# A change to a kernel

A Trainium2 kernel in raw Bass. Each change is traced through the code before it is run; then its result is given, and at the end why.

## The inputs

The reference program's inputs, by name, type and shape:

~~~text
x: float32 [4, 256, 128]
ctx_1024: float32 [4, 256, 128]
mask_1x1xSxS2_ik0: int32 [1, 1, 256, 256]
mask_BxS2_bk0: bool [4, 256]
L0_xattn_w_q: float32 [128, 128]
L0_xattn_b_q: float32 [128]
L0_xattn_w_k: float32 [128, 128]
L0_xattn_b_k: float32 [128]
L0_xattn_w_v: float32 [128, 128]
L0_xattn_b_v: float32 [128]
L0_xattn_w_o: float32 [128, 128]
L0_xattn_b_o: float32 [128]
L0_ffn_classifier_weight: float32 [40, 128]
L0_ffn_e_score_correction_bias: float32 [40]
L0_ffn_gate_up_proj: float32 [40, 128, 128]
L0_ffn_down_proj: float32 [32, 128, 64]
L1_xattn_Wq: float32 [128, 128]
L1_xattn_bq: float32 [128]
L1_xattn_Wk: float32 [128, 128]
L1_xattn_bk: float32 [128]
L1_xattn_Wo: float32 [128, 128]
L1_xattn_bo: float32 [128]
L1_ffn_scale: float32 [128]
L1_ffn_centroids: float32 [8, 128]
L1_ffn_up_w: float32 [8, 128, 512]
L1_ffn_down_w: float32 [8, 256, 128]
~~~

## The kernel

This version passes the check below. Parts that the changes do not touch are left out, as marked.

~~~python
import math
from contextlib import ExitStack
import numpy as np
import concourse.bass as bass
from concourse import mybir
F32 = mybir.dt.float32
F32R = mybir.dt.float32r
BF16 = mybir.dt.bfloat16
I32 = mybir.dt.int32
U8 = mybir.dt.uint8
ALU = mybir.AluOpType
ACT = mybir.ActivationFunctionType
AX = mybir.AxisListType
P = 128
B, S, D = 4, 256, 128
T = B * S
TILES = T // P
QT = S // P
H0, DK = 16, 8
PAIRS = H0 // 2
QUADS = H0 // 4
VW = DK + 1
E_ROUTED, E_ZERO, TOP_K, ROUTE_SCALE = 32, 8, 6, 2.5
E_ALL = E_ROUTED + E_ZERO
E1 = 8
UNITS = 16
CHUNK = UNITS * P
GROUPS, GT = 2, 512
MASKED = -float(2 ** 30)
W_PARTS = 3
NEG = -3.0e38
TAKEN = 3.0e38
LN_EPS, RMS_EPS = 1e-5, 1e-6
LAG = 3
A_SLOTS = B * PAIRS
B_START = PAIRS + LAG
SLOTS = A_SLOTS + B_START + 1
DOWN_LAG = 3
SM = {}
# ... lines 40 to 45 left out
SMALL = _at
SMALL_QK = SM["wv"][0]
ROW_BV, ROW_BO, ROW_BO1, ROW_EB = 0, D, 2 * D, 3 * D
ROWS = 3 * D + E_ALL
def misc_uses():
    uses = []
    for s in range(SLOTS):
        uses += [t for t in slot_tasks(s) if t[0] in MISC_READER]
    for stage in (0, 1):
        for g in range(GROUPS):
            for u in range(UNITS):
                uses += [t for t in unit_tasks(stage, g, u) if t[0] in MISC_READER]
    uses += [("final", GROUPS - 1)]
    return uses
MISC_READER = {
    "notfull": "dve", "xT": "act", "qproj": "dve", "kproj": "dve", "vproj": "dve", "maxT": "dve", "ctx0": "dve",
    "ctx1": "dve", "ctxT": "act", "oproj": "dve", "xT2": "dve", "logits": "dve", "wT": "dve", "yT": "dve",
    "k1proj": "act", "xT3": "act", "q1": "act", "s1": "act", "s1_": "act", "pT": "act", "pT_": "act", "pv1": "act",
    "oproj1": "dve", "xT4": "dve", "dist": "dve", "ohT": "dve", "final": "dve",
}
PREP = {"kproj": 3, "xT": 3, "qproj": 4, "vproj": 6}
TAIL = {"ctx0": 0, "ctx1": 0, "ctxT": 1, "oproj": 2, "norm": 3, "xT2": 4, "logits": 5, "route": 6, "wT": 7}
SECOND = {"yT": 3, "norm2": 4, "k1proj": 4, "xT3": 5, "q1": 6, "s1": 7, "s1_": 7, "pT": 8, "pT_": 8, "pv1": 9,
          "oproj1": 10, "norm3": 11, "xT4": 12, "dist": 13, "ohT": 14}
def slot_tasks(s):
    tasks = []
    if s == 0:
        return [("kproj", 0), ("xT", 0), ("notfull", 0), ("qproj", 0), ("kproj", 1), ("xT", 1), ("qproj", 1), ("vproj", 0)]
    if s == 3:
        tasks.append(("vproj", 1))
    for b in range(B):
        for name, at in PREP.items():
            first = 8 if b == B - 1 else 0
            if b > 1 and s == PAIRS * (b - 2) + at + first // 2 + (2 if b == B - 1 else 0):
                tasks.append((name, b))
        if s == PAIRS * (b + 1):
            tasks.append(("maxT", b))
        tasks += tail_tasks(s, b)
    return tasks
def tail_tasks(s, b):
    return [(name, b) for name, at in TAIL.items() if s == PAIRS * b + B_START + PAIRS + 1 + at]
def unit_tasks(stage, g, u):
    tasks = []
    if stage == 0 and g == 0:
        tasks += tail_tasks(SLOTS + u, B - 1)
    if (stage, g) in ((0, 1), (1, 0)):
        tasks += [(name, g ^ 1) for name, at in SECOND.items() if u == at]
    if stage == 1 and g == 1 and u == SECOND["yT"]:
        tasks.append(("final", 0))
    return tasks
def misc_index(task):
    return misc_uses().index(task)
def misc_reads(task):
    uses = misc_uses()
    k = uses.index(task)
    return sum(1 for t in uses[:k + 1] if MISC_READER[t[0]] == MISC_READER[task[0]])
def build(nc, x, ctx_t, ctx_tok, mask_q, mask_k, pad, small, rows, experts, ident, rope, sel, out):
    with ExitStack() as ctx:
        def sb(name, shape, dt=F32):
            return ctx.enter_context(nc.sbuf_tensor(name, shape, dt))
        def sem(name):
            return ctx.enter_context(nc.semaphore(name))
        psum = ctx.enter_context(nc.psum_tensor("psum", [P, 8, 512], F32))
        qk_scratch = nc.dram_tensor("qk_scratch", [B, 2, 2, 2, DK * PAIRS, S], F32, kind="Internal").ap()
# ... lines 110 to 119 left out
        id32 = sb("id32", [P, P])
# ... lines 121 to 123 left out
        ropet = sb("ropet", [P, 4, S])
        maskb = sb("maskb", [P, 2, QT, S], BF16)
        allmasked = sb("allmasked", [P, QT])
        iddiag = sb("iddiag", [P, QT, P])
        ones16 = iddiag[0:1, 0, 0:P // 2].bitcast(BF16)
        ones = sb("ones", [P, P])
        padneg = sb("padneg", [P, B, S], BF16)
        seln = sb("seln", [P, UNITS, P], BF16)
        ctxT = sb("ctxT", [P, T])
# ... lines 133 to 147 left out
        maskq_i = pvT[:, :, :].bitcast(I32).rearrange("p (m t) k -> p m t k", m=2)
# ... lines 149 to 160 left out
        rt_w = sb("rt_w", [P, QT, E_ALL])
        rt_ws = sb("rt_ws", [P, 2, QT, W_PARTS * E_ROUTED])
        rt_b = sb("rt_b", [P, QT, E_ROUTED], BF16)
        rt_r = sb("rt_r", [P, QT, E_ROUTED])
        rt_zw = sb("rt_zw", [P, QT])
        cls32 = xnT
        wT = sb("wT", [P, T], BF16)
        raw = sb("raw", [P, 2, CHUNK // 2])
# ... lines 169 to 189 left out
        in_x, in_x1, in_xrest, in_ctx0, in_ctx, in_qkw, in_small, in_ident, in_rope, in_ropek, in_mask, in_rows, in_pad, in_late = (
            sem(n) for n in ("in_x", "in_x1", "in_xrest", "in_ctx0", "in_ctx", "in_qkw", "in_small", "in_ident", "in_rope", "in_ropek",
                             "in_mask", "in_rows", "in_pad", "in_late"))
        ones_rows = sem("ones_rows")
        in_raw = [sem(f"in_raw{i}") for i in range(12)]
# ... lines 195 to 200 left out
        misc_full, misc_dve, misc_act = sem("misc_full"), sem("misc_dve"), sem("misc_act")
        consts_ready, masks_ready, norm_stats, normed = (sem(n) for n in ("consts_ready", "masks_ready", "norm_stats", "normed"))
        rot_ready, v_ready, maxes_read, maxrow_ready, ctxn_ready, neg_ready = (
            sem(n) for n in ("rot_ready", "v_ready", "maxes_read", "maxrow_ready", "ctxn_ready", "neg_ready"))
        x2_ready, xs_ready, ws_ready, wT_ready = (sem(n) for n in ("x2_ready", "xs_ready", "ws_ready", "wT_ready"))
        hidden_ready, up_read, nm1_ready, dve_consts, qk_ready, xf_ready, xlo_ready, routed, fin_ready, x4_ready = (
            sem(n) for n in ("hidden_ready", "up_read", "nm1_ready", "dve_consts", "qk_ready", "xf_ready", "xlo_ready",
                             "routed", "fin_ready", "x4_ready"))
        rstd_ready, qks_ready, pool_consts, wsplit, lo_ready, acc4_ready = (
            sem(n) for n in ("rstd_ready", "qks_ready", "pool_consts", "wsplit", "lo_ready", "acc4_ready"))
        exps_done, pv_evicted, act_exp_rt, silu_ready, hi_ready, y_evicted, exp1_done, whi_ready, xsq_done, qhi_ready = (
            sem(n) for n in ("exps_done", "pv_evicted", "act_exp_rt", "silu_ready", "hi_ready", "y_evicted",
                             "exp1_done", "whi_ready", "xsq_done", "qhi_ready"))
        scores_max, scores_exp, pv_done, gates_done, wb_done, y_done = (
            sem(n) for n in ("scores_max", "scores_exp", "pv_done", "gates_done", "wb_done", "y_done"))
        def hs(n):
            if n % 4 < 2:
                room = parts[:, 1024 * (n % 4):1024 * (n % 4 + 1)]
            elif n < 2 * UNITS:
                room = ws1[:, 2, n % 4 - 2, CHUNK // 2:CHUNK]
            else:
                room = ws0[:, 0, n % 4 - 2, 0:CHUNK // 2]
            return room.rearrange("p (l t) -> p l t", l=2)
        def small_w(name):
            return sm[:, SM[name][0]:SM[name][1]]
        def misc_bank(task):
            return psum[:, 6 + misc_index(task) % 2, :]
        BANK_PV = 4
        def a_bank(s):
            return 2 if s < B_START and s % 2 == 1 else 0
        def ln_index(kind, b):
            return LN_ORDER.index((kind, b))
        block = ctx.enter_context(nc.Block())
        LN_ORDER = [(0, 0), (0, 1)]
        for s in range(SLOTS):
# ... lines 236 to 247 left out
        def _(sp):
            def x_batches(lo, hi, signal):
                sp.dma_start(x_in[:, QT * lo:QT * hi, :],
                             x[S * lo:S * hi, :].rearrange("(t p) d -> p t d", p=P)).then_inc(signal, 16)
# ... lines 252 to 263 left out
            def late_loads():
                x_batches(2, B, in_xrest)
                sp.dma_start(sg[:, :, :], sel[:, 0:1024]).then_inc(in_late, 16)
                sp.dma_start(h32[:, :, :], sel[:, 1024:2048]).then_inc(in_late, 16)
                sp.dma_start(pad8, pad.to_broadcast([P, T])).then_inc(in_pad, 16)
                sp.dma_start(ctxk[:, :, :], ctx_tok.rearrange("(t p) d -> p t d", p=P)).then_inc(in_late, 16)
            def stack_batch(b):
                for t, written, done in ((1, scratch_k[b], 2 * b + 1), (0, scratch_q[b], 2 * b + 2)):
                    sp.wait_ge(qks_ready, done)
                    for r in range(2):
                        sp.dma_start(qk_scratch[b, r, t].rearrange("l c q -> c l q"),
                                     qks[64 * r:64 * (r + 1), b % 2, t, :, :].bitcast(F32)).then_inc(written, 16)
                    sp.wait_ge(written, 32)
                    if b >= 3 and t == 1:
                        sp.wait_ge(scores_exp, PAIRS * (b - 2))
                    for r in range(2):
                        src = qk_scratch[b, r, t].rearrange("l (d j) q -> l d (j q)", j=PAIRS)
                        dst = stacks[64 * r:64 * r + 32, t, b % 3, :, :].bitcast(F32).rearrange("c j q -> c (j q)")
                        if t == 0:
                            sp.dma_start(dst, src.unsqueeze(0).to_broadcast([2, 2, DK, PAIRS * S])).then_inc(stack_in[b], 16)
                        else:
                            for k in range(2):
                                sp.dma_start(dst[16 * k:16 * (k + 1), :],
                                             src[k].unsqueeze(0).to_broadcast([2, DK, PAIRS * S])).then_inc(stack_in[b], 16)
            def maxrow_batch(b):
                sp.wait_ge(maxrow_ready, b + 1)
                for r in range(2):
                    sp.dma_start(stacks[64 * r + 32:64 * r + 33, 0, b % 3, :, :].bitcast(F32),
                                 maxrow[PAIRS * r:PAIRS * (r + 1), b % 2, :].bitcast(F32)).then_inc(maxrow_in[b], 16)
            late_loads()
            for s in range(SLOTS):
                for name, b in slot_tasks(s):
                    if name == "kproj":
                        stack_batch(b)
                    if name == "maxT":
                        maxrow_batch(b)
            for g in range(GROUPS):
                sp.wait_ge(fin_ready, g + 1)
                sp.dma_start(out[GT * g:GT * (g + 1), :].rearrange("(t p) d -> p t d", p=P),
                             acc[:, 4 * g:4 * g + 4, :]).then_inc(out_done, 16)
            sp.wait_ge(out_done, 16 * GROUPS)
        @block.gpsimd
        def _(pool):
            own = [0]
            def then(ins):
                own[0] += 1
                ins.then_inc(pool_self, 1)
                pool.wait_ge(pool_self, own[0])
            nc.gpsimd.memset(half[:, :, :], -0.5)
            nc.gpsimd.memset(ones[:, :], 1.0)
            nc.gpsimd.memset(wT[:, :], 0.0).then_inc(pool_consts, 1)
            pool.wait_ge(pool_consts, 1)
            def ones_beside_keys(buffer):
                for r in range(2):
                    nc.gpsimd.memset(stacks[64 * r + 32:64 * r + 33, 1, buffer, :, :].bitcast(F32), 1.0).then_inc(ones_rows, 1)
                pool.wait_ge(ones_rows, 2 * (buffer + 1))
            ones_beside_keys(0)
            def inv_sqrt(n, at):
                pool.wait_ge(norm_stats, n + 1)
                then(nc.gpsimd.tensor_scalar_add(veps[:, at, :], mv[:, at, :, 1], LN_EPS))
                nc.gpsimd.tensor_tensor(rstd[:, at, :], veps[:, at, :], half[:, 0, :], ALU.pow).then_inc(rstd_ready, 1)
            def inv_sqrt_group(n, with_rms):
                pool.wait_ge(norm_stats, n + 1)
                then(nc.gpsimd.tensor_scalar_add(veps[:, :, :], mv[:, :, :, 1], LN_EPS))
                last = nc.gpsimd.tensor_tensor(rstd[:, :, :], veps[:, :, :], half[:, :, :], ALU.pow)
                if with_rms:
                    then(last)
                    then(nc.gpsimd.tensor_tensor(rms[:, 0, :, :], mv[:, :, :, 1], rstd[:, :, :], ALU.mult))
                    then(nc.gpsimd.tensor_tensor(rms[:, 0, :, :], rms[:, 0, :, :], rstd[:, :, :], ALU.mult))
                    then(nc.gpsimd.tensor_scalar_add(rms[:, 0, :, :], rms[:, 0, :, :], RMS_EPS))
                    then(nc.gpsimd.tensor_tensor(rms[:, 1, :, :], rms[:, 0, :, :], half[:, :, :], ALU.pow))
                    last = nc.gpsimd.tensor_tensor(rms[:, 2, :, :], rms[:, 1, :, :], rstd[:, :, :], ALU.mult)
                last.then_inc(rstd_ready, 1)
            def split_qk(b, t):
                pool.wait_ge(qhi_ready, 2 * b + 2 - t)
                nc.gpsimd.tensor_tensor(qks[:, b % 2, t, 1, :], qk[:, t, :], qks[:, b % 2, t, 0, :].bitcast(F32),
                                        ALU.subtract).then_inc(qks_ready, 1)
            def split_weights(i):
                c, q = i // 4, i % 4
                pool.wait_ge(whi_ready, i + 1)
                ws = (ws0 if c < 3 else ws1)[:, c % 3, :, 512 * q:512 * (q + 1)]
                src = raw[:, (i // 2) % 2, 512 * (q % 2):512 * (q % 2 + 1)]
                nc.gpsimd.tensor_tensor(ws[:, 1, :], src, ws[:, 0, :].bitcast(F32), ALU.subtract).then_inc(wsplit, 1)
            inv_sqrt(0, 0)
            inv_sqrt(1, 1)
            wi = 0
            for s in range(SLOTS):
                if s in (1, 2):
                    pool.wait_ge(qks_ready, 4)
                    ones_beside_keys(s)
                for name, b in slot_tasks(s):
                    if name in ("qproj", "kproj"):
                        split_qk(b, int(name == "kproj"))
                    if name == "vproj" and 2 <= b + 1 < B:
                        inv_sqrt(ln_index(0, b + 1), ln_index(0, b + 1) % 2)
                    if name == "oproj":
                        inv_sqrt(ln_index(1, b), ln_index(1, b) % 2)
                if s % 3 == 2 and wi < 12:
                    split_weights(wi)
                    wi += 1
            n_unit = 0
            for stage in (0, 1):
                for g in range(GROUPS):
                    for u in range(UNITS):
                        n = n_unit
                        for name, b in unit_tasks(stage, g, u):
                            if name == "oproj":
                                inv_sqrt(ln_index(1, b), ln_index(1, b) % 2)
                            if name == "yT":
                                inv_sqrt_group(ln_index(2, b), False)
                            if name == "oproj1":
                                inv_sqrt_group(ln_index(3, b), True)
                            if name == "dist":
                                for t in range(4):
                                    last = nc.gpsimd.tensor_scalar(xn[:, t // 2, t % 2, :], xres[:, t // 2, t % 2, :],
# ... lines 379 to 381 left out
                                nc.gpsimd.tensor_tensor(acc[:, 4 * b:4 * b + 4, :],
                                                        xres[:, :, :, :].rearrange("p a t d -> p (a t) d"),
                                                        xn[:, :, :, :].rearrange("p a t d -> p (a t) d"),
                                                        ALU.add).then_inc(acc4_ready, 1)
                        pool.wait_ge(hi_ready, n + 1)
                        nc.gpsimd.tensor_tensor(hs(n)[:, 1, :], h32[:, n % 2, :], hs(n)[:, 0, :].bitcast(F32),
                                                ALU.subtract).then_inc(lo_ready, 1)
                        if wi < 24 and n % 2 == 1 and (wi < 22 or n > 2 * UNITS + DOWN_LAG):
                            split_weights(wi)
# ... lines 391 to 393 left out
        def _(act):
            def unpack_selectors():
                act.wait_ge(in_late, 48)
                nc.scalar.copy(seln[:, 0:8, :], sg[:, :, :].rearrange("p a (b n) -> p (a b) n", n=P))
                nc.scalar.copy(seln[:, 8:16, :], h32[:, :, :].rearrange("p a (b n) -> p (a b) n", n=P)).then_inc(act_self, 1)
                act.wait_ge(act_self, 1)
            def split_weights(i):
                c, q = i // 4, i % 4
                if q % 2 == 0:
                    act.wait_ge(in_raw[i // 2], 16)
                if q % 2 == 0 and 4 <= i + 2 and i >= 2 and i // 2 + 1 < 12:
                    act.wait_ge(wsplit, i)
                    k = i // 2 + 1
                    nc.scalar.dma_start(raw[:, k % 2, :],
                                        experts[:, k // 2, 1024 * (k % 2):1024 * (k % 2 + 1)]).then_inc(in_raw[k], 16)
                if i == 12:
                    act.wait_ge(scores_exp, A_SLOTS)
                if i == 22:
                    act.wait_ge(y_done, 2 * UNITS)
                ws = (ws0 if c < 3 else ws1)[:, c % 3, :, 512 * q:512 * (q + 1)]
                src = raw[:, (i // 2) % 2, 512 * (q % 2):512 * (q % 2 + 1)]
                nc.scalar.copy(ws[:, 0, :], src).then_inc(whi_ready, 1)
            def evict(task, dst, src, bias=None):
                act.wait_ge(misc_full, misc_index(task) + 1)
                if bias is None:
                    nc.scalar.copy(dst, src).then_inc(misc_act, 1)
                else:
                    nc.scalar.activation(dst, src, ACT.Identity, bias=bias).then_inc(misc_act, 1)
            def misc_task(name, b):
                task = (name, b)
                m = misc_bank(task) if name in MISC_READER else None
                if name == "xT":
                    evict(task, xnT[:, b % 2, :], m[:, 0:S])
                    if b == 0:
                        for k in range(2):
                            nc.scalar.dma_start(raw[:, k, :], experts[:, 0, 1024 * k:1024 * (k + 1)]).then_inc(in_raw[k], 16)
                elif name in ("qproj", "kproj"):
                    t = int(name == "kproj")
                    act.wait_ge(qk_ready, 2 * b + 2 - t)
                    if b >= 2:
                        act.wait_ge((scratch_k if t else scratch_q)[b - 2], 32)
                    nc.scalar.copy(qks[:, b % 2, t, 0, :], qk[:, t, :]).then_inc(qhi_ready, 1)
                elif name == "ctxT":
                    evict(task, ctxnT[:, b % 2, :], m[:, 0:S])
                elif name == "logits":
                    act.wait_ge(neg_ready, b + 1)
                    for t in range(QT):
                        last = nc.scalar.activation(rt_e[:, t, :], rt_s[:, t, :], ACT.Exp,
                                                    bias=rt_neg[:, t:t + 1], accum_out=rt_sum[:, t:t + 1])
                    last.then_inc(act_exp_rt, 1)
                elif name == "k1proj":
                    evict(task, k1T[:, :, :].rearrange("p b k -> p (b k)"), m, small_w("bk1"))
                elif name == "xT3":
                    evict(task, xT3[:, :, :].rearrange("p b q -> p (b q)"), m)
                elif name == "q1":
                    evict(task, q1T[:, :, :].rearrange("p b q -> p (b q)"), m, small_w("bq1"))
                elif name in ("s1", "s1_"):
                    k = int(name == "s1_")
                    act.wait_ge(nm1_ready, 2 * b + k + 1)
                    for t in range(QT):
                        last = nc.scalar.activation(sm1[:, k, t, :], m[:, S * t:S * (t + 1)], ACT.Exp,
                                                    bias=nm1[:, k, t:t + 1], accum_out=sum1[:, k, t:t + 1])
                    last.then_inc(misc_act, 1)
                elif name in ("pT", "pT_"):
                    evict(task, pT1[:, int(name == "pT_"), :, :], m.rearrange("p (k q) -> p k q", k=QT))
                elif name == "pv1":
                    evict(task, q1T[:, :, :].rearrange("p b q -> p (b q)"), m)
                elif name == "xT4":
                    act.wait_ge(xf_ready, b + 1)
                    nc.scalar.copy(xs[:, 0, GT * b:GT * (b + 1)], cls32[:, :, :].rearrange("p a q -> p (a q)"))
                    nc.scalar.activation(xsq[:, :, :], cls32[:, :, :], ACT.Square).then_inc(xsq_done, 1)
            for s in range(SLOTS):
                t = s - B_START
                if 0 <= t < A_SLOTS:
                    act.wait_ge(scores_exp, t + 1)
                    if t >= 4:
                        act.wait_ge(pv_done, t - 3)
                    nc.scalar.activation(probs[:, t % 4, :, :, :],
                                         psum[:, 2:4, :].rearrange("p r (k q) -> p r k q", k=QT),
                                         ACT.Exp).then_inc(exps_done, 1)
                if t >= 4 and t % 4 == 0:
                    c = t // 4 - 1
                    act.wait_ge(pv_done, 4 * (c + 1))
                    if c == 0:
                        act.wait_ge(masks_ready, 1)
                    elif c % 2 == 0:
                        act.wait_ge(misc_full, misc_index(("ctx1", c // 2 - 1)) + 1)
                    nc.scalar.copy(pvT[:, 2 * (c % 2):2 * (c % 2) + 2, :],
                                   psum[:, BANK_PV + c % 2, :].rearrange("p (a q) -> p a q", a=2)).then_inc(pv_evicted, 1)
                for name, b in slot_tasks(s):
                    misc_task(name, b)
                if s == 5:
                    unpack_selectors()
                if s % 3 == 2 and s // 3 < 12:
                    split_weights(s // 3)
            def hidden_high(n):
                act.wait_ge(hidden_ready, n + 1)
                if n >= 4:
                    act.wait_ge(y_done, n - 3)
                nc.scalar.copy(hs(n)[:, 0, :], h32[:, n % 2, :]).then_inc(hi_ready, 1)
            wi = 12
            for n in range(4 * UNITS):
                stage, g, u = n // (2 * UNITS), (n // UNITS) % 2, n % UNITS
                act.wait_ge(gates_done, n + 1)
                if n >= 2:
                    act.wait_ge(hidden_ready, n - 1)
                nc.scalar.activation(sg[:, n % 2, :], psum[:, n % 2, :], ACT.Silu).then_inc(silu_ready, 1)
                if wi < 24 and n % 2 == 1 and (wi < 22 or n > 2 * UNITS + DOWN_LAG):
                    split_weights(wi)
# ... lines 503 to 505 left out
                if u == DOWN_LAG - 1 and n > UNITS:
                    k = n // UNITS - 1
                    act.wait_ge(y_done, UNITS * (k + 1))
                    if k >= 1:
                        act.wait_ge(misc_full, misc_index(("yT", k - 1) if k < 3 else ("final", 0)) + 1)
# ... lines 511 to 518 left out
        def _(dve):
            own = [0]
            def then(ins):
                own[0] += 1
                ins.then_inc(dve_self, 1)
                dve.wait_ge(dve_self, own[0])
            def norm_begin(at, src):
                for t in range(QT):
                    last = nc.vector.bn_stats(stats[:, at, t, :], src[:, t, :])
                then(last)
                for t in range(QT):
                    last = nc.vector.bn_aggr(mv[:, at, t, :], stats[:, at, t, :])
                last.then_inc(norm_stats, 1)
            def norm_begin_group(src):
                for t in range(4):
                    last = nc.vector.bn_stats(stats[:, t // 2, t % 2, :], src(t))
                then(last)
                for t in range(4):
                    last = nc.vector.bn_aggr(mv[:, t // 2, t % 2, :], stats[:, t // 2, t % 2, :])
                last.then_inc(norm_stats, 1)
            def norm_end(n, src):
                dve.wait_ge(rstd_ready, n + 1)
                for t in range(QT):
                    last = nc.vector.tensor_scalar(xn[:, n % 2, t, :], src[:, t, :], mv[:, n % 2, t, 0:1],
                                                   rstd[:, n % 2, t:t + 1], ALU.subtract, ALU.mult)
                last.then_inc(normed, 1)
# ... lines 545 to 549 left out
            nc.vector.memset(d_rep[:, :, :], NEG).then_inc(dve_consts, 1)
            dve.wait_ge(in_x, 16)
            norm_begin(0, x_in[:, 0:QT, :])
            dve.wait_ge(in_ident, 16)
            nc.vector.tensor_copy(id16[:, :], id32[:, :])
            norm_end(0, x_in[:, 0:QT, :])
            dve.wait_ge(in_mask, 32)
            then(nc.vector.tensor_scalar(maskb[:, :, :, :], maskq_i[:, :, :, :], 0.0, MASKED, ALU.is_equal, ALU.mult))
            then(nc.vector.tensor_reduce(allmasked[:, :], maskb[:, 0, :, :], AX.X, ALU.max))
            then(nc.vector.tensor_scalar(allmasked[:, :], allmasked[:, :], -1.0, None, ALU.is_gt))
            for t in range(QT):
                last = nc.vector.tensor_scalar(iddiag[:, t, :], id32[:, :], allmasked[:, t:t + 1], None, ALU.mult)
            last.then_inc(masks_ready, 1)
            dve.wait_ge(dve_consts, 1)
            def late_consts():
                dve.wait_ge(in_small, 16)
                nc.vector.tensor_scalar(c2[:, 0, :], small_w("cent"), 2.0, None, ALU.mult)
                nc.vector.scalar_tensor_tensor(c2[:, 1, :], small_w("cent"), -1.0, small_w("cent"), ALU.mult, ALU.mult)
                nc.vector.memset(ones16, 1.0).then_inc(consts_ready, 1)
                dve.wait_ge(in_rows, 16)
                dve.wait_ge(in_pad, 16)
                then(nc.vector.tensor_scalar(padneg[:, :, :], pad8.rearrange("p (b k) -> p b k", b=B), NEG, None,
                                             ALU.mult))
            def misc_task(name, b):
                task = (name, b)
                if name in MISC_READER:
                    m = misc_bank(task)
                    if MISC_READER[name] != "dve" and name not in ("s1", "s1_"):
                        return
                    dve.wait_ge(misc_full, misc_index(task) + 1)
                if name == "notfull":
                    dve.wait_ge(in_rope, 16)
                    for t in range(2):
                        last = nc.vector.tensor_tensor(ropet[:, t, :], ropet[:, t, :], m[:, 0:S], ALU.mult)
                    last.then_inc(misc_dve, 1)
                    dve.wait_ge(misc_dve, misc_reads(task))
                elif name in ("qproj", "kproj"):
                    t, names = (0, ("bq", "bqr")) if name == "qproj" else (1, ("bk", "bkr"))
                    nc.vector.scalar_tensor_tensor(rot[:, b % 2, t, 0, :], m[:, 0:S], small_w(names[0]),
                                                   ropet[:, 2 * t, :] if t else ropet[:, 0, :], ALU.add, ALU.mult)
                    nc.vector.scalar_tensor_tensor(rot[:, b % 2, t, 1, :], m[:, S:2 * S], small_w(names[1]),
                                                   ropet[:, 2 * t + 1, :] if t else ropet[:, 1, :], ALU.add,
                                                   ALU.mult).then_inc(misc_dve, 1)
                    dve.wait_ge(misc_dve, misc_reads(task))
                    if b >= 1:
                        dve.wait_ge(qks_ready, 2 * b - t)
                    nc.vector.tensor_tensor(qk[:, t, :], rot[:, b % 2, t, 0, :], rot[:, b % 2, t, 1, :],
                                            ALU.add).then_inc(qk_ready, 1)
                elif name == "vproj":
                    if b >= 3:
                        dve.wait_ge(pv_done, PAIRS * (b - 2))
                    for k in range(QT):
                        last = nc.vector.tensor_tensor(
# ... lines 603 to 634 left out
                elif name == "logits":
                    then(nc.vector.tensor_copy(rt_s[:, :, :], m[:, 0:64 * QT].rearrange("p (t e) -> p t e", t=QT)[:, :, 0:E_ALL]))
                    nc.vector.tensor_reduce(rt_neg[:, :], m[:, 0:64 * QT].rearrange("p (t e) -> p t e", t=QT)[:, :, 0:E_ALL],
                                            AX.X, ALU.max, negate=True).then_inc(misc_dve, 1)
                    dve.wait_ge(misc_dve, misc_reads(task))
                    nc.vector.memset(rt_zw[:, 1:2], 0.0).then_inc(neg_ready, 1)
                elif name == "route":
# ... lines 642 to 650 left out
                        last = nc.vector.max(rt_top[:, t, :], rt_sel[:, t, :])
                    then(last)
                    then(nc.vector.tensor_copy(rt_rep[:, :, 0:TOP_K], rt_top[:, :, 0:TOP_K]))
                    for t in range(QT):
                        last = nc.vector.match_replace(rt_mr[:, t, :], rt_rep[:, t, :], rt_sel[:, t, :], TAKEN)
                    then(last)
                    then(nc.vector.scalar_tensor_tensor(rt_w[:, :, :], rt_mr[:, :, 0:E_ALL], TAKEN, rt_s[:, :, :],
                                                        ALU.is_equal, ALU.mult))
                    then(nc.vector.tensor_scalar(rt_w[:, :, :], rt_w[:, :, :], ROUTE_SCALE, None, ALU.mult))
                    then(nc.vector.tensor_reduce(rt_zw[:, :], rt_w[:, :, E_ROUTED:E_ALL], AX.X, ALU.add))
                    for t in range(QT):
                        nc.vector.scalar_tensor_tensor(acc[:, 2 * b + t, :], xn[:, n % 2, t, :], rt_zw[:, t:t + 1],
                                                       xres[:, b % 2, t, :], ALU.mult, ALU.add)
                    left = rt_w[:, :, 0:E_ROUTED]
                    for i in range(W_PARTS):
                        part = rt_ws[:, b % 2, :, E_ROUTED * i:E_ROUTED * (i + 1)]
                        then(nc.vector.tensor_copy(rt_b[:, :, :], left))
                        if i < W_PARTS - 1:
                            nc.vector.tensor_copy(part, rt_b[:, :, :])
                            then(nc.vector.tensor_tensor(rt_r[:, :, :], left, rt_b[:, :, :], ALU.subtract))
                            left = rt_r[:, :, :]
                        else:
                            nc.vector.tensor_copy(part, rt_b[:, :, :]).then_inc(routed, 1)
                elif name == "wT":
                    if b == 0:
                        dve.wait_ge(pool_consts, 1)
                    nc.vector.tensor_copy(wT[0:W_PARTS * E_ROUTED, S * b:S * (b + 1)], m[0:W_PARTS * E_ROUTED, 0:S]).then_inc(misc_dve, 1)
                elif name == "ohT":
                    nc.vector.tensor_copy(wT[0:W_PARTS * E_ROUTED, GT * b:GT * (b + 1)], m[0:W_PARTS * E_ROUTED, :]).then_inc(misc_dve, 1)
                elif name == "yT":
                    nc.vector.tensor_tensor(acc[:, 4 * b:4 * b + 4, :], acc[:, 4 * b:4 * b + 4, :],
                                            m.rearrange("p (t d) -> p t d", t=4), ALU.add).then_inc(misc_dve, 1)
                    dve.wait_ge(misc_dve, misc_reads(task))
                    norm_begin_group(lambda t: acc[:, 4 * b + t, :])
                elif name == "norm2":
# ... lines 686 to 740 left out
                elif name == "final":
                    nc.vector.tensor_tensor(acc[:, 4 * b:4 * b + 4, :], acc[:, 4 * b:4 * b + 4, :],
                                            m.rearrange("p (t d) -> p t d", t=4), ALU.add).then_inc(misc_dve, 1)
                    dve.wait_ge(misc_dve, misc_reads(task))
                    nc.vector.memset(rt_zw[:, 1:2], 0.0).then_inc(fin_ready, 1)
            for s in range(SLOTS):
                if s < A_SLOTS:
                    b, j = s // PAIRS, s % PAIRS
                    if s == 0:
                        for task in slot_tasks(0):
                            if task == ("kproj", 0):
                                dve.wait_ge(in_qkw, 16)
                                dve.wait_ge(in_ropek, 16)
                            if task == ("kproj", 1):
                                dve.wait_ge(in_x1, 16)
                                norm_begin(1, x_in[:, QT:2 * QT, :])
                            if task == ("xT", 1):
                                norm_end(1, x_in[:, QT:2 * QT, :])
                            if task == ("vproj", 0):
                                dve.wait_ge(in_rows, 16)
                            misc_task(*task)
                    dve.wait_ge(scores_max, s + 1)
                    bank = a_bank(s)
                    nc.vector.tensor_reduce(negmax[:, b % 2, :, :].rearrange("p t (r j) -> p r t j", r=2)[:, :, :, j],
                                            psum[:, bank:bank + 2, :].rearrange("p r (t k) -> p r t k", t=QT), AX.X,
                                            ALU.max, negate=True).then_inc(maxes_read, 1)
                if s > 0:
                    for name, b in slot_tasks(s):
# ... lines 769 to 788 left out
        def _(pe):
            uses = misc_uses()
            def claim(task):
                k = uses.index(task)
                if k >= 2:
                    prev = uses[k - 2]
                    pe.wait_ge(misc_dve if MISC_READER[prev[0]] == "dve" else misc_act, misc_reads(prev))
                return misc_bank(task)
            def mm(o, w, r, start=True, stop=True):
                return nc.tensor.matmul(o, w, r, start=start, stop=stop, skip_group_check=True)
            def split3(o, wh, wl, xh, xl, start, stop):
                mm(o, wh, xh, start, False)
                mm(o, wh, xl, False, False)
                return mm(o, wl, xh, False, stop)
            def misc_task(name, b):
                task = (name, b)
                if name not in MISC_READER:
                    return
                m = claim(task)
                last = None
                if name == "notfull":
                    pe.wait_ge(masks_ready, 1)
                    pe.wait_ge(pool_consts, 1)
                    for t in range(QT):
                        last = mm(m[:, P * t:P * (t + 1)], ones[:, :], iddiag[:, t, :])
                elif name == "k1proj":
                    last = mm(m, small_w("wk1"), ctxT[:, GT * b:GT * (b + 1)])
                elif name == "xT":
                    k = ln_index(0, b)
                    if b == 0:
                        pe.wait_ge(in_ident, 16)
                    pe.wait_ge(normed, k + 1)
                    for t in range(QT):
                        last = nc.tensor.transpose(m[:, P * t:P * (t + 1)], xn[:, k % 2, t, :], id32[:, :])
                elif name == "qproj":
                    pe.wait_ge(misc_act, misc_reads(("xT", b)))
                    mm(m[:, 0:S], small_w("wq"), xnT[:, b % 2, :])
                    last = mm(m[:, S:2 * S], small_w("wqr"), xnT[:, b % 2, :])
                elif name == "kproj":
                    pe.wait_ge(in_ctx0 if b == 0 else in_ctx, 16)
                    pe.wait_ge(in_qkw, 16)
                    mm(m[:, 0:S], small_w("wk"), ctxT[:, S * b:S * (b + 1)])
# ... lines 831 to 914 left out
                elif name == "ohT":
                    pe.wait_ge(misc_dve, misc_reads(("dist", b)))
                    for t in range(4):
                        last = nc.tensor.transpose(m[0:W_PARTS * E_ROUTED, P * t:P * (t + 1)], d_oh[:, t // 2, t % 2, :], id32[:, :])
                last.then_inc(misc_full, 1)
            for task in slot_tasks(0):
                misc_task(*task)
            for s in range(SLOTS):
                t = s - B_START
                has_a, has_b = s < A_SLOTS, 0 <= t < A_SLOTS
                a_b, a_j, b_b, b_j = s // PAIRS, s % PAIRS, t // PAIRS, t % PAIRS
                if has_a:
                    reads = s if s >= 1 and a_bank(s) == a_bank(s - 1) else s - 1
                    if reads >= 1:
# ... lines 929 to 936 left out
                    for q in range(QT):
                        for r in range(2):
                            rows_r = slice(64 * r, 64 * r + 32)
                            last = mm(psum[:, bank + r, S * q:S * (q + 1)], stacks[rows_r, 0, a_b % 3, a_j, P * q:P * (q + 1)],
                                      stacks[rows_r, 1, a_b % 3, a_j, :], False, q == QT - 1)
                    last.then_inc(scores_max, 1)
                if has_b:
                    if t == 0:
# ... lines 945 to 1025 left out
def rope_tables():
    inv = (1.0 / 10000.0 ** (np.arange(0, DK, 2, dtype=np.float32) / DK)).astype(np.float32)
    f = np.arange(S, dtype=np.float32)[None, :] * np.concatenate([inv, inv])[:, None]
    cos, sin = np.cos(f), np.sin(f)
    sign = np.array([-1.0] * (DK // 2) + [1.0] * (DK // 2), np.float32)[:, None]
    one = np.stack([cos / math.sqrt(DK), sign * sin / math.sqrt(DK), cos, sign * sin], axis=1)
    return np.tile(np.repeat(one, PAIRS, axis=0), (2, 1, 1)).astype(np.float32)
def selectors():
    m = np.zeros((P, UNITS, P), np.float32)
    for u in range(UNITS):
        for e in range(2):
            for i in range(W_PARTS):
                m[E_ROUTED * i + 2 * u + e, u, 64 * e:64 * (e + 1)] = 1.0
    return m.reshape(P, UNITS * P)
def kernel(x, ctx_1024, mask_1x1xSxS2_ik0, mask_BxS2_bk0, L0_xattn_w_q, L0_xattn_b_q, L0_xattn_w_k, L0_xattn_b_k,
# ... lines 1041 to 1060 left out
    experts = np.stack([
        gu[:, 0].transpose(2, 0, 1).reshape(D, CHUNK),
        gu[:, 1].transpose(2, 0, 1).reshape(D, CHUNK),
        a(L0_ffn_down_proj).transpose(0, 2, 1).reshape(UNITS, P, D).transpose(1, 0, 2).reshape(P, CHUNK),
        up1[:, :, 1].transpose(1, 0, 2).reshape(D, CHUNK),
        up1[:, :, 0].transpose(1, 0, 2).reshape(D, CHUNK),
        a(L1_ffn_down_w).reshape(UNITS, P, D).transpose(1, 0, 2).reshape(P, CHUNK)], axis=1)
# ... lines 1068 to 1075 left out
    aps = [nc.dram_tensor(k, v.shape, mybir.dt.from_np(v.dtype), kind="ExternalInput").ap() for k, v in arrays.items()]
    out = nc.dram_tensor("out", (T, D), F32, kind="ExternalOutput").ap()
# ... lines 1078 to 1081 left out
~~~

## The check

Each version is built for the chip and then run in the instruction-level simulator with its race detector on. The run must end, and the outputs must be finite and agree with the reference within bounds. A version can fail by a data race, a semaphore race, a deadlock, NaN or inf, wrong values, a read of memory that it has not written, or a refusal by the build. The simulator fills memory that was never written with NaN and refuses most reads of bytes that still belong to an earlier tile. The race detector takes semaphore waits and drains, with what follows from them, as order. Queue order serves between TensorE's matmuls and transposes, except in the row-tile case below; on another engine it does not order a compute instruction's write after an earlier compute instruction's read, whatever the distance. It also counts as data races, when nothing orders them, two engines on one PSUM bank and 32-partition quadrant, reads included; two matmuls from different row tiles of one tiling mode into one bank and quadrant; and two Pool instructions in which different Q7 cores both read or both write the same 16 partitions, the cores being counted from each operand's start partition. A wait on an engine's compute instruction covers its earlier compute instructions. Most reads of SBUF or PSUM bytes last written under another tensor's name are refused, padding included.

## Change 1, to the kernel above

~~~diff
--- before.py
+++ after.py
@@ -58,19 +58,19 @@
     uses += [("final", GROUPS - 1)]
     return uses
 MISC_READER = {
-    "notfull": "dve", "xT": "act", "qproj": "dve", "kproj": "dve", "vproj": "dve", "maxT": "dve", "ctx0": "dve",
+    "xT": "act", "qproj": "dve", "kproj": "dve", "vproj": "dve", "maxT": "dve", "ctx0": "dve",
     "ctx1": "dve", "ctxT": "act", "oproj": "dve", "xT2": "dve", "logits": "dve", "wT": "dve", "yT": "dve",
     "k1proj": "act", "xT3": "act", "q1": "act", "s1": "act", "s1_": "act", "pT": "act", "pT_": "act", "pv1": "act",
     "oproj1": "dve", "xT4": "dve", "dist": "dve", "ohT": "dve", "final": "dve",
 }
 PREP = {"kproj": 3, "xT": 3, "qproj": 4, "vproj": 6}
-TAIL = {"ctx0": 0, "ctx1": 0, "ctxT": 1, "oproj": 2, "norm": 3, "xT2": 4, "logits": 5, "route": 6, "wT": 7}
+TAIL = {"ctx0": 0, "ctx1": 0, "ctxT": 1, "oproj": 2, "norm": 4, "xT2": 5, "logits": 7, "route": 8, "wT": 10}
 SECOND = {"yT": 3, "norm2": 4, "k1proj": 4, "xT3": 5, "q1": 6, "s1": 7, "s1_": 7, "pT": 8, "pT_": 8, "pv1": 9,
           "oproj1": 10, "norm3": 11, "xT4": 12, "dist": 13, "ohT": 14}
 def slot_tasks(s):
     tasks = []
     if s == 0:
-        return [("kproj", 0), ("xT", 0), ("notfull", 0), ("qproj", 0), ("kproj", 1), ("xT", 1), ("qproj", 1), ("vproj", 0)]
+        return [("kproj", 0), ("xT", 0), ("qproj", 0), ("kproj", 1), ("xT", 1), ("qproj", 1), ("vproj", 0)]
     if s == 3:
         tasks.append(("vproj", 1))
     for b in range(B):
@@ -206,13 +206,14 @@
         hidden_ready, up_read, nm1_ready, dve_consts, qk_ready, xf_ready, xlo_ready, routed, fin_ready, x4_ready = (
             sem(n) for n in ("hidden_ready", "up_read", "nm1_ready", "dve_consts", "qk_ready", "xf_ready", "xlo_ready",
                              "routed", "fin_ready", "x4_ready"))
+        rw_ready = sem("rw_ready")
         rstd_ready, qks_ready, pool_consts, wsplit, lo_ready, acc4_ready = (
             sem(n) for n in ("rstd_ready", "qks_ready", "pool_consts", "wsplit", "lo_ready", "acc4_ready"))
         exps_done, pv_evicted, act_exp_rt, silu_ready, hi_ready, y_evicted, exp1_done, whi_ready, xsq_done, qhi_ready = (
             sem(n) for n in ("exps_done", "pv_evicted", "act_exp_rt", "silu_ready", "hi_ready", "y_evicted",
                              "exp1_done", "whi_ready", "xsq_done", "qhi_ready"))
-        scores_max, scores_exp, pv_done, gates_done, wb_done, y_done = (
-            sem(n) for n in ("scores_max", "scores_exp", "pv_done", "gates_done", "wb_done", "y_done"))
+        notfull_done, scores_max, scores_exp, pv_done, gates_done, wb_done, y_done = (
+            sem(n) for n in ("notfull_done", "scores_max", "scores_exp", "pv_done", "gates_done", "wb_done", "y_done"))
         def hs(n):
             if n % 4 < 2:
                 room = parts[:, 1024 * (n % 4):1024 * (n % 4 + 1)]
@@ -226,6 +227,7 @@
         def misc_bank(task):
             return psum[:, 6 + misc_index(task) % 2, :]
         BANK_PV = 4
+        BANK_NOTFULL = 5
         def a_bank(s):
             return 2 if s < B_START and s % 2 == 1 else 0
         def ln_index(kind, b):
@@ -290,11 +292,12 @@
                 for r in range(2):
                     sp.dma_start(stacks[64 * r + 32:64 * r + 33, 0, b % 3, :, :].bitcast(F32),
                                  maxrow[PAIRS * r:PAIRS * (r + 1), b % 2, :].bitcast(F32)).then_inc(maxrow_in[b], 16)
-            late_loads()
             for s in range(SLOTS):
                 for name, b in slot_tasks(s):
                     if name == "kproj":
                         stack_batch(b)
+                        if b == 0:
+                            late_loads()
                     if name == "maxT":
                         maxrow_batch(b)
             for g in range(GROUPS):
@@ -338,6 +341,18 @@
                 pool.wait_ge(qhi_ready, 2 * b + 2 - t)
                 nc.gpsimd.tensor_tensor(qks[:, b % 2, t, 1, :], qk[:, t, :], qks[:, b % 2, t, 0, :].bitcast(F32),
                                         ALU.subtract).then_inc(qks_ready, 1)
+            def split_routing(b):
+                pool.wait_ge(rw_ready, b + 1)
+                left = rt_w[:, :, 0:E_ROUTED]
+                for i in range(W_PARTS):
+                    part = rt_ws[:, b % 2, :, E_ROUTED * i:E_ROUTED * (i + 1)]
+                    then(nc.gpsimd.tensor_copy(rt_b[:, :, :], left))
+                    if i < W_PARTS - 1:
+                        then(nc.gpsimd.tensor_copy(part, rt_b[:, :, :]))
+                        then(nc.gpsimd.tensor_tensor(rt_r[:, :, :], left, part, ALU.subtract))
+                        left = rt_r[:, :, :]
+                    else:
+                        nc.gpsimd.tensor_copy(part, rt_b[:, :, :]).then_inc(routed, 1)
             def split_weights(i):
                 c, q = i // 4, i % 4
                 pool.wait_ge(whi_ready, i + 1)
@@ -345,7 +360,6 @@
                 src = raw[:, (i // 2) % 2, 512 * (q % 2):512 * (q % 2 + 1)]
                 nc.gpsimd.tensor_tensor(ws[:, 1, :], src, ws[:, 0, :].bitcast(F32), ALU.subtract).then_inc(wsplit, 1)
             inv_sqrt(0, 0)
-            inv_sqrt(1, 1)
             wi = 0
             for s in range(SLOTS):
                 if s in (1, 2):
@@ -354,10 +368,14 @@
                 for name, b in slot_tasks(s):
                     if name in ("qproj", "kproj"):
                         split_qk(b, int(name == "kproj"))
+                    if (name, b) == ("qproj", 0):
+                        inv_sqrt(1, 1)
                     if name == "vproj" and 2 <= b + 1 < B:
                         inv_sqrt(ln_index(0, b + 1), ln_index(0, b + 1) % 2)
                     if name == "oproj":
                         inv_sqrt(ln_index(1, b), ln_index(1, b) % 2)
+                    if name == "route":
+                        split_routing(b)
                 if s % 3 == 2 and wi < 12:
                     split_weights(wi)
                     wi += 1
@@ -369,6 +387,8 @@
                         for name, b in unit_tasks(stage, g, u):
                             if name == "oproj":
                                 inv_sqrt(ln_index(1, b), ln_index(1, b) % 2)
+                            if name == "route":
+                                split_routing(b)
                             if name == "yT":
                                 inv_sqrt_group(ln_index(2, b), False)
                             if name == "oproj1":
@@ -424,9 +444,6 @@
                 m = misc_bank(task) if name in MISC_READER else None
                 if name == "xT":
                     evict(task, xnT[:, b % 2, :], m[:, 0:S])
-                    if b == 0:
-                        for k in range(2):
-                            nc.scalar.dma_start(raw[:, k, :], experts[:, 0, 1024 * k:1024 * (k + 1)]).then_inc(in_raw[k], 16)
                 elif name in ("qproj", "kproj"):
                     t = int(name == "kproj")
                     act.wait_ge(qk_ready, 2 * b + 2 - t)
@@ -480,8 +497,11 @@
                         act.wait_ge(misc_full, misc_index(("ctx1", c // 2 - 1)) + 1)
                     nc.scalar.copy(pvT[:, 2 * (c % 2):2 * (c % 2) + 2, :],
                                    psum[:, BANK_PV + c % 2, :].rearrange("p (a q) -> p a q", a=2)).then_inc(pv_evicted, 1)
-                for name, b in slot_tasks(s):
+                for name, b in sorted(slot_tasks(s), key=lambda task: (s == 0 and task[1], task[0] != "xT")):
                     misc_task(name, b)
+                if s == 0:
+                    for k in range(2):
+                        nc.scalar.dma_start(raw[:, k, :], experts[:, 0, 1024 * k:1024 * (k + 1)]).then_inc(in_raw[k], 16)
                 if s == 5:
                     unpack_selectors()
                 if s % 3 == 2 and s // 3 < 12:
@@ -553,14 +573,20 @@
             dve.wait_ge(in_ident, 16)
             nc.vector.tensor_copy(id16[:, :], id32[:, :])
             norm_end(0, x_in[:, 0:QT, :])
-            dve.wait_ge(in_mask, 32)
-            then(nc.vector.tensor_scalar(maskb[:, :, :, :], maskq_i[:, :, :, :], 0.0, MASKED, ALU.is_equal, ALU.mult))
-            then(nc.vector.tensor_reduce(allmasked[:, :], maskb[:, 0, :, :], AX.X, ALU.max))
-            then(nc.vector.tensor_scalar(allmasked[:, :], allmasked[:, :], -1.0, None, ALU.is_gt))
-            for t in range(QT):
-                last = nc.vector.tensor_scalar(iddiag[:, t, :], id32[:, :], allmasked[:, t:t + 1], None, ALU.mult)
-            last.then_inc(masks_ready, 1)
             dve.wait_ge(dve_consts, 1)
+            def masks():
+                dve.wait_ge(in_mask, 32)
+                then(nc.vector.tensor_scalar(maskb[:, :, :, :], maskq_i[:, :, :, :], 0.0, MASKED, ALU.is_equal, ALU.mult))
+                then(nc.vector.tensor_reduce(allmasked[:, :], maskb[:, 0, :, :], AX.X, ALU.max))
+                then(nc.vector.tensor_scalar(allmasked[:, :], allmasked[:, :], -1.0, None, ALU.is_gt))
+                for t in range(QT):
+                    last = nc.vector.tensor_scalar(iddiag[:, t, :], id32[:, :], allmasked[:, t:t + 1], None, ALU.mult)
+                last.then_inc(masks_ready, 1)
+                dve.wait_ge(notfull_done, 1)
+                dve.wait_ge(in_rope, 16)
+                for t in range(2):
+                    last = nc.vector.tensor_tensor(ropet[:, t, :], ropet[:, t, :], psum[:, BANK_NOTFULL, 0:S], ALU.mult)
+                then(last)
             def late_consts():
                 dve.wait_ge(in_small, 16)
                 nc.vector.tensor_scalar(c2[:, 0, :], small_w("cent"), 2.0, None, ALU.mult)
@@ -577,13 +603,7 @@
                     if MISC_READER[name] != "dve" and name not in ("s1", "s1_"):
                         return
                     dve.wait_ge(misc_full, misc_index(task) + 1)
-                if name == "notfull":
-                    dve.wait_ge(in_rope, 16)
-                    for t in range(2):
-                        last = nc.vector.tensor_tensor(ropet[:, t, :], ropet[:, t, :], m[:, 0:S], ALU.mult)
-                    last.then_inc(misc_dve, 1)
-                    dve.wait_ge(misc_dve, misc_reads(task))
-                elif name in ("qproj", "kproj"):
+                if name in ("qproj", "kproj"):
                     t, names = (0, ("bq", "bqr")) if name == "qproj" else (1, ("bk", "bkr"))
                     nc.vector.scalar_tensor_tensor(rot[:, b % 2, t, 0, :], m[:, 0:S], small_w(names[0]),
                                                    ropet[:, 2 * t, :] if t else ropet[:, 0, :], ALU.add, ALU.mult)
@@ -654,23 +674,16 @@
                     for t in range(QT):
                         last = nc.vector.match_replace(rt_mr[:, t, :], rt_rep[:, t, :], rt_sel[:, t, :], TAKEN)
                     then(last)
+                    if b >= 1:
+                        dve.wait_ge(routed, b)
                     then(nc.vector.scalar_tensor_tensor(rt_w[:, :, :], rt_mr[:, :, 0:E_ALL], TAKEN, rt_s[:, :, :],
                                                         ALU.is_equal, ALU.mult))
-                    then(nc.vector.tensor_scalar(rt_w[:, :, :], rt_w[:, :, :], ROUTE_SCALE, None, ALU.mult))
+                    nc.vector.tensor_scalar(rt_w[:, :, :], rt_w[:, :, :], ROUTE_SCALE, None, ALU.mult).then_inc(rw_ready, 1)
+                    dve.wait_ge(rw_ready, b + 1)
                     then(nc.vector.tensor_reduce(rt_zw[:, :], rt_w[:, :, E_ROUTED:E_ALL], AX.X, ALU.add))
                     for t in range(QT):
                         nc.vector.scalar_tensor_tensor(acc[:, 2 * b + t, :], xn[:, n % 2, t, :], rt_zw[:, t:t + 1],
                                                        xres[:, b % 2, t, :], ALU.mult, ALU.add)
-                    left = rt_w[:, :, 0:E_ROUTED]
-                    for i in range(W_PARTS):
-                        part = rt_ws[:, b % 2, :, E_ROUTED * i:E_ROUTED * (i + 1)]
-                        then(nc.vector.tensor_copy(rt_b[:, :, :], left))
-                        if i < W_PARTS - 1:
-                            nc.vector.tensor_copy(part, rt_b[:, :, :])
-                            then(nc.vector.tensor_tensor(rt_r[:, :, :], left, rt_b[:, :, :], ALU.subtract))
-                            left = rt_r[:, :, :]
-                        else:
-                            nc.vector.tensor_copy(part, rt_b[:, :, :]).then_inc(routed, 1)
                 elif name == "wT":
                     if b == 0:
                         dve.wait_ge(pool_consts, 1)
@@ -751,6 +764,8 @@
                             if task == ("kproj", 0):
                                 dve.wait_ge(in_qkw, 16)
                                 dve.wait_ge(in_ropek, 16)
+                            if task == ("qproj", 0):
+                                masks()
                             if task == ("kproj", 1):
                                 dve.wait_ge(in_x1, 16)
                                 norm_begin(1, x_in[:, QT:2 * QT, :])
@@ -805,13 +820,7 @@
                 if name not in MISC_READER:
                     return
                 m = claim(task)
-                last = None
-                if name == "notfull":
-                    pe.wait_ge(masks_ready, 1)
-                    pe.wait_ge(pool_consts, 1)
-                    for t in range(QT):
-                        last = mm(m[:, P * t:P * (t + 1)], ones[:, :], iddiag[:, t, :])
-                elif name == "k1proj":
+                if name == "k1proj":
                     last = mm(m, small_w("wk1"), ctxT[:, GT * b:GT * (b + 1)])
                 elif name == "xT":
                     k = ln_index(0, b)
@@ -919,6 +928,12 @@
                 last.then_inc(misc_full, 1)
             for task in slot_tasks(0):
                 misc_task(*task)
+                if task == ("qproj", 0):
+                    pe.wait_ge(masks_ready, 1)
+                    pe.wait_ge(pool_consts, 1)
+                    for t in range(QT):
+                        last = mm(psum[:, BANK_NOTFULL, P * t:P * (t + 1)], ones[:, :], iddiag[:, t, :])
+                    last.then_inc(notfull_done, 1)
             for s in range(SLOTS):
                 t = s - B_START
                 has_a, has_b = s < A_SLOTS, 0 <= t < A_SLOTS
~~~

### Trace

1. Hunks in order.
- `MISC_READER`, `TAIL`, `slot_tasks(0)`: "notfull" leaves the misc rotation (banks 6 and 7). "norm" moves 3→4, "xT2" 4→5, "logits" 5→7, "route" 6→8, "wT" 7→10.
- Semaphores: `rw_ready` and `notfull_done` are new, as is `BANK_NOTFULL = 5`.
- SP: `late_loads()` moves behind `stack_batch(0)`.
- Pool: `split_routing(b)` is new (`rt_w`, `rt_b`, `rt_r`, `rt_ws`). `inv_sqrt(1, 1)` moves behind `split_qk(0, 0)`.
- ACT: tasks are sorted with xT first; the first `raw` loads move to the end of slot 0.
- DVE: `masks()` runs before qproj 0. The routing split is removed, and waits on `routed` and `rw_ready` are added.
- PE: the notfull matmuls follow qproj 0 and write bank 5.

2. Notfull: can `masks()` block? PE runs kproj0, xT0, qproj0, then waits for `masks_ready` 1. Its claim for qproj0 (index 2) needs `misc_dve` 1, given by DVE's kproj0, which precedes `masks()`. DVE increments `masks_ready`, then waits for `notfull_done` 1. PE also needs `pool_consts` 1, from Pool's first memsets. The chain advances. DVE's reads of bank 5 follow `notfull_done`, and `then(last)` completes them before qproj0 reads `ropet[:, 0:2]`. kproj0 reads only `ropet` planes 2 and 3, so it does not need the product.

3. Removed notfull waits: `misc_full` and `misc_dve` for that task are replaced by `notfull_done` and `then`. The operands are fp32 SBUF `ones` and `iddiag` with a PSUM output of 2 × 128 columns, inside one bank. VectorE takes one PSUM input there, which is legal. The next printed use of bank 5 is the odd `BANK_PV + c % 2`, many slots later; its PE side is left out.

4. ACT order in slot 0. The key gives xT0, kproj0, qproj0, vproj0 (no branch on ACT), xT1, kproj1, qproj1. Pool runs split(0,1), split(0,0), `inv_sqrt(1, 1)`, then batch 1. DVE's kproj1 waits for `qks_ready` 1, already reachable. `norm_end(1)` waits for `rstd_ready` 2, which needs `qhi_ready` 2, from ACT's qproj0, which precedes xT1. PE then fills xT1, and ACT evicts it. No cycle forms. In later slots xT falls at 3 and 17, while ctxT is at 21 or beyond, so the `misc_act` order still agrees with `misc_reads`.

5. SP: `stack_batch(0)` needs `qks_ready` 1 and 2, then its own scratch writes. Neither printed chain needs a late load. The loads of `sg` and `h32` precede `unpack_selectors`, which waits for `in_late` 48. Do any users inside slot 0 need `in_xrest`? The printed slot 0 on DVE uses `in_x` and `in_x1` only.

6. `split_routing` operands: all are SBUF tensors, with no PSUM operand for Pool. Each dependent pair carries `then`, which waits on the Pool instruction's own completion. Removing DVE's split leaves `left - part` with `part` equal to the bf16-rounded value in fp32, the same number as before.
Reuse across batches: DVE waits `routed >= b` before rewriting `rt_w`, and Pool waits `rw_ready >= b + 1`. For b = 0: `rw_ready` 1, `routed` 1. For b = 1: DVE waits for `routed` 1, then `rw_ready` 2 and `routed` 2. These work if every batch is visited in turn.

7. Is every batch visited? The constants: PAIRS = 8, B_START = 8 + 3 = 11, A_SLOTS = 32, SLOTS = 32 + 11 + 1 = 44, so slots are 0..43. `tail_tasks` fires at `s == PAIRS * b + B_START + PAIRS + 1 + at`, that is 8b + 20 + at.
- b = 0: norm 24, xT2 25, logits 27, route 28, wT 30.
- b = 1: norm 32, xT2 33, logits 35, route 36, wT 38.
- b = 2: ctx0 36, norm 40, xT2 41, logits 43, route 44, wT 46.
- b = 3: ctx0 44, route 52, wT 54.
Batch 2's route and wT lie past the last slot, 43. In the passing code its wT was at 36 + 7 = 43, exactly the last slot.

8. Does the unit loop pick them up? `if stage == 0 and g == 0: tasks += tail_tasks(SLOTS + u, B - 1)` asks only for batch 3. The `SECOND` names include neither route nor wT. So `("route", 2)` and `("wT", 2)` are generated nowhere, for any engine, and `misc_uses()` does not contain `("wT", 2)`.

9. Follow batch 3. Its route is at u = 52 - 44 = 8 of stage 0, group 0. On DVE: `if b >= 1: dve.wait_ge(routed, b)` waits for 3. `routed` is incremented only by `split_routing`, once per call; earlier calls were b = 0 (slot 28) and b = 1 (slot 36). Its value is 2.

10. On Pool at the same u = 8: `split_routing(3)` begins with `pool.wait_ge(rw_ready, b + 1)`, that is 4. DVE has incremented `rw_ready` for b = 0 and 1 only, value 2. DVE's next increment lies behind its wait for 3. Even with that wait passed, `rw_ready` would be 3. Is there another source for either semaphore? The printed code has one increment for each, inside these two bodies; the DVE split that formerly gave `routed` is removed. Both engines stop for good.

11. Remaining places. `xn` and `xres[b % 2]` for route(0) at slot 28 are read before the next tail norm at 32 and the same-parity oproj(2) at 38. logits(1) at 35 follows route(0), so `rt_s` is intact. Pool's `rt_ws` rewrite for a later batch follows DVE's `misc_full` wait for the earlier wT. The raw loads at the end of slot 0 precede the first `split_weights` wait on `in_raw[0]` in slot 2. Could left-out code look up `misc_reads(("wT", 2))` and stop the Python build? Those lines are not printed, and the verdict does not rest on them. PE's gates and wT waits are likewise partly left out.

12. Weighing. The missing batch-2 route would also leave wrong columns of `wT` and no routed `acc` for that batch, but the run cannot end to compare them. The stop in steps 9 and 10 holds on every schedule: DVE wants `routed` 3 with 2 given, Pool wants `rw_ready` 4 with 2 given. No printed access earlier is unordered. The forecast is a deadlock in the first group of units, at u = 8.

Verdict before the run: it deadlocks (chance of passing: 2 in 100).

### Result

The version deadlocked.

~~~text
DeadlockException: Deadlock detected!
simulate(): machine quiescent with 25 timeline(s) still parked — deadlock:
  core 0 I-139: parked on SemWait { wait: SyncWait { sync_type: semaphore, id: 172, ant_name: Some("fin_ready"), wait_mode: sem_ge_imm, wait_value: Some(1), wait_reg: None }, receive_overhead_ns: 0 }
  core 0 I-1600: parked on SemWait { wait: SyncWait { sync_type: semaphore, id: 171, ant_name: Some("routed"), wait_mode: sem_ge_imm, wait_value: Some(3), wait_reg: None }, receive_overhead_ns: 7 }
  core 0 I-289: parked on SemWait { wait: SyncWait { sync_type: semaphore, id: 174, ant_name: Some("rw_ready"), wait_mode: sem_ge_imm, wait_value: Some(4), wait_reg: None }, receive_overhead_ns: 35 }
[cut]
~~~

## Trying a fix

Steps 7 to 10 found this fault. The message's I-1600 waits for `routed` 3 and I-289 for `rw_ready` 4, the waits of route 3, after batch 2's route was dropped. `fin_ready` 1 is the SP waiting downstream. The message is cut there. The unit loop must issue batch 2's overflow.

~~~diff
--- before.py
+++ after.py
@@ -88,5 +88,6 @@
     tasks = []
     if stage == 0 and g == 0:
-        tasks += tail_tasks(SLOTS + u, B - 1)
+        for b in range(B):
+            tasks += tail_tasks(SLOTS + u, b)
     if (stage, g) in ((0, 1), (1, 0)):
         tasks += [(name, g ^ 1) for name, at in SECOND.items() if u == at]
~~~

Route 2 now falls at u = 0 and wT 2 at u = 2, so `routed` reaches 3 before route 3 at u = 8. Both precede group 1, which needs those columns of `wT`. Batch 2 comes before batch 3 in each shared task list, and their `rt_ws` and `xres` halves differ. The risk is left-out unit code that assumes only batch 3 there, or a race that the deadlock hid. Chance of passing: 80 in 100.

The patched version passed the check.

The run confirms that with `tail_tasks` asked for each b the program ends with values within bounds and no race reported; it was not run on a chip. The patch cures the fault, adds no wait and gives up no part of the change. That group 1 needs the batch 2 columns of `wT` in time was a guess at left-out lines. No printed line shows a second place to mend.

## Why change 1 failed

The deciding rule comes from the code: `routed` and `rw_ready` get one increment per batch, so each task of each batch must appear exactly once over the two loops; one batch's tasks may be divided between them. Before the change the last task of batch 2 fell exactly on the last slot, and only that protected the unit loop's request for B - 1 alone. A chip would hang too (not run); the Trainium skill's page on debugging hangs lists an unsatisfiable set of semaphore waits as a cause.

The trace in hindsight. The forecast was right, and by the real cause. Steps 7 to 10 decided it, and they hold. Step 5 rested partly on left-out lines, since the call of `late_consts` is not printed, and so did the PE users of bank 5 in step 3. The patched version keeps the bank 5 notfull path, the late loads and the Pool split, and its run showed no fault in them. Step 11's possible build stop on a lookup of wT of batch 2 did not occur: the run reached the simulator.

To carry over. When a change moves the offsets of a software-pipelined task table, compute the last slot of every batch's tasks, and check that each task past the loop end is picked up by the following loop, not only those of the last batch.
